# A change to a kernel

A Trainium2 kernel in raw Bass. Each change is traced through the code before it is run; then its result is given, and at the end why.

## The inputs

From the reference program:

~~~python
kernel_name = 'mk_vit_tower_cls_d1_tok_img256_r4_d1f86f'
~~~

The reference program's inputs, by name, type and shape:

~~~text
x: float32 [64, 64, 64, 1]
cls_tok: float32 [1, 1, 64]
L0_tok_p_w: float32 [3, 32]
L0_tok_p_b: float32 [32]
L0_tok_fw1: float32 [4, 32, 32, 12, 12, 2]
L0_tok_fw2: float32 [4, 32, 32, 12, 12, 2]
L0_tok_w_w: float32 [4, 32, 32]
L0_tok_w_b: float32 [4, 32]
L0_tok_bn_g: float32 [4, 32]
L0_tok_bn_b: float32 [4, 32]
L0_tok_q_w: float32 [32, 1]
L0_tok_q_b: float32 [1]
L0_attn_kln_weight: float32 [8, 1, 8]
L0_attn_kln_bias: float32 [8, 1, 8]
L0_attn_vln_weight: float32 [8, 1, 8]
L0_attn_vln_bias: float32 [8, 1, 8]
L0_ffn_router_w: float32 [8, 64]
L0_ffn_w1: float32 [8, 64, 64]
L0_ffn_b1: float32 [8, 64]
L0_ffn_w2: float32 [8, 64, 64]
L0_ffn_b2: float32 [8, 64]
~~~

## The kernel

This version passes the check below. Parts that the changes do not touch are left out, as marked.

~~~python
import numpy as np
import concourse.bass as bass
from concourse import mybir
from contextlib import ExitStack
BATCH, SIDE, CHANNELS, LAYERS = 64, 64, 32, 4
KX_HALF, KY = 12, 12
KX = 2 * KX_HALF
KYH = KY // 2
POSITIONS = SIDE * SIDE
SAMPLES = BATCH * POSITIONS
QUAD = 4
QUADS = BATCH // QUAD
FEATURE_ROWS = 3
PASSES = LAYERS - 1
RING = 6
BN_EPS = 1e-5
HEADS, HEAD_DIM = 8, 8
DIM = HEADS * HEAD_DIM
EXPERTS = 8
TOKENS = SIDE + 1
LN_EPS = 1e-5
SLOTS = BATCH // 2 + 1
GRID_LINE = np.linspace(0.0, 1.0, SIDE, dtype=np.float32)
GRID_SPREAD = float(np.mean((GRID_LINE.astype(np.float64) - 0.5) ** 2))
# ... lines 25 to 66 left out
def shape_tables():
# ... lines 68 to 82 left out
    line = np.tile(GRID_LINE - np.float32(0.5), (128, 1))
    picks = np.tile(np.repeat(np.eye(EXPERTS, dtype=np.float32), 64, axis=1), (3, 1))
    falling = np.tile(np.arange(EXPERTS, 0, -1, dtype=np.float32), (128, 1))
# ... lines 86 to 88 left out
def tower_kernel(nc, images, p_rows, p_cols, mode_w, conv_w, conv_t, layer_cols, q_cols, cls_tok, head_rows,
# ... lines 90 to 94 left out
    ALU = mybir.AluOpType
    ACT = mybir.ActivationFunctionType
    AX = mybir.AxisListType
    dram = lambda name, shape: nc.dram_tensor(name, shape, fp32, kind="Internal").ap()
    maps_d = dram("maps", [PASSES, QUADS, 128, POSITIONS])
    mixed_d = dram("mixed_modes", [2 * KX, KYH, CHANNELS, 2 * BATCH])
    half_d = dram("half_inverse", [KY * 2, 4, 16, BATCH * CHANNELS])
# ... lines 102 to 105 left out
    with ctx:
        def sem(name):
            return ctx.enter_context(nc.semaphore(name))
        def sems(name, n=2):
            return [sem(f"{name}{i}") for i in range(n)]
        SMALL_R = 2560
        ARENA = 53032 - 2 * POSITIONS - SMALL_R
        with nc.sbuf_tensor("inputs", [128, 2 * POSITIONS], fp32) as inputs:
            pass
        inputs_r = ctx.enter_context(nc.sbuf_tensor("inputs_r", [128, 2 * POSITIONS], fp32r))
        small_r = ctx.enter_context(nc.sbuf_tensor("small_r", [128, SMALL_R], fp32r))
        arena = ctx.enter_context(nc.sbuf_tensor("arena", [128, ARENA], fp32))
        ps = ctx.enter_context(nc.psum_tensor("ps", [128, 8, 512], fp32))
        view = lambda at, n: arena[:, at:at + n]
        A_MODES = 0
        A_RING = A_MODES + BATCH * KY * KX_HALF
        A_OUT = A_RING + RING * 768
        A_P = A_OUT + 2 * POSITIONS
        A_G = A_P + POSITIONS
        A_YT = A_G + 2 * 2048
        A_STAGE = A_YT + 2048
        A_SMALL = 37200
# ... lines 128 to 143 left out
        first_map = view(A_OUT, POSITIONS)
        part = view(A_OUT + POSITIONS, 48 * CHANNELS).rearrange("p (k c) -> p k c", c=CHANNELS)
        spect = view(A_G, 576)
        expand = view(A_G + 576, BATCH * CHANNELS)
# ... lines 148 to 158 left out
        def take(n):
            top[0] += n
            return view(top[0] - n, n)
# ... lines 162 to 167 left out
        MASKS = 128 + 128 + 32 + 64 + 8 + 32 + 3 + 64
# ... lines 169 to 196 left out
        SCRATCH = top[0]
# ... lines 198 to 219 left out
        g_in = sems("g_in")
        map_st = sems("map_st")
        a_full, a_free = sems("a_full"), sems("a_free")
        h_turned, y_full, y_turned = sem("h_turned"), sem("y_full"), sem("y_turned")
# ... lines 224 to 231 left out
        COLS = SLOTS * DIM
        MAPS = (BATCH // 2) * DIM
        TCOLS = SLOTS * 128
# ... lines 235 to 249 left out
        def take_r(n):
            used[0] += n
            return inputs_r[:, used[0] - n:used[0]]
        def take_in(n):
            used[0] += n
            return inputs[:, used[0] - n:used[0]]
# ... lines 256 to 281 left out
        J_CT = J_UP + 12
        J_OUT = J_CT + 3
        SPREAD = tuple((c, min(1024, TCOLS - c)) for c in range(0, TCOLS, 1024))
        GROUPS = ((0, 8), (8, 8))
        tok_st = sems("tok_st", len(GROUPS))
        NORMED = ((BATCH // 2, 1), *((2 * a, 2 * n) for a, n in GROUPS))
        PARTS = ((0, 2048), (2048, 2048), (4096, 128))
        def bank(k):
            return 4 * (k % 2)
        def wait_full(eng, k):
            eng.wait_ge(job_full[k % 2], k // 2 + 1)
        def wait_evacuated(eng, k):
            eng.wait_ge(job_ev[k % 2], k // 2 + 1)
        LATE = 10
        LATE_TABLES = 1
        LAYER_TABLES = 5 * LAYERS + 5 + QUAD
        def sync_constants(sp):
            sp.dma_start(as_slots(h0)[:, BATCH // 2, :], cls_tok.broadcast_to([128, DIM])).then_inc(cls_in, 16)
        def sync_late_constants(sp):
            for i in range(2):
                rows = slice(64 * i, 64 * i + 64)
                sp.dma_start(router[rows], router_t).then_inc(tok_in, 16)
                sp.dma_start(w1[rows].rearrange("p (e f) -> p e f", e=EXPERTS), w1_t).then_inc(tok_in, 16)
            sp.dma_start(w2, w2_rows).then_inc(tok_in, 16)
            sp.dma_start(b1, b1_cols).then_inc(tok_in, 16)
            sp.dma_start(picks[0:24], picks_d).then_inc(tok_in, 16)
            for i in range(3):
                sp.dma_start(b2[8 * i:8 * i + 8], b2_rows).then_inc(tok_in, 16)
        def group_load(sp, c):
            quad, n = GROUPS[c]
            sp.dma_start(as_slots(h0)[:, 2 * quad:2 * (quad + n), :],
                         tok_d[QUAD * quad:QUAD * (quad + n)].rearrange("(s e) r (u y) -> (e r u) s y", e=2, y=DIM))\
              .then_inc(tok_st[c], 16)
        def sync_tokens(sp):
            o = as_slots(dev)
            for i in range(2):
                sp.wait_ge(out_ready, i + 1)
                for e in range(2):
                    sp.dma_start(out[32 * i + e:32 * i + 32:2, 1:TOKENS, :].rearrange("s t d -> t s d"),
                                 o[64 * e:64 * e + 64, 16 * i:16 * i + 16, :]).then_inc(stored, 16)
            sp.wait_ge(out_ready, 3)
            sp.dma_start(out[:, 0, :], o[0:BATCH, BATCH // 2, :]).then_inc(stored, 16)
            sp.wait_ge(stored, 80)
        def spans(a, n):
            return slice(a, a + n), slice(HEADS * a, HEADS * (a + n))
        def first_root(act, i):
            sl, hd = spans(*NORMED[i // 2])
            which, step = i % 2, i + 1
            act.wait_ge(ln_sum, step)
            if which == 0:
                nc.scalar.activation(s3[:, sl], s2[:, sl], ACT.Sqrt, bias=eps_col, scale=1.0 / DIM)\
                    .then_inc(ln_root, 1)
            else:
                nc.scalar.activation(g3[:, hd], g2[:, hd], ACT.Sqrt, bias=0.0, scale=1.0 / (HEAD_DIM - 1))\
                    .then_inc(ln_root, 1)
        def scalar_tokens(act):
            def evac(k, dst, rows, width):
                wait_full(act, k)
                src = ps[0:rows, bank(k):bank(k) + 4, :].rearrange("p b n -> p (b n)")[:, 0:width]
                return nc.scalar.copy(dst, src)
            def last_root(i, a, n):
                act.wait_ge(ln_sum, 2 * len(NORMED) + 1 + i)
                nc.scalar.activation(s3[:, a:a + n], s2[:, a:a + n], ACT.Sqrt, bias=eps_col, scale=1.0 / DIM)\
                    .then_inc(ln_root, 1)
# ... lines 346 to 355 left out
            def gelu(p):
                for i, (at, n) in enumerate(PARTS):
                    k = J_UP + 3 * p + i
                    wait_full(act, k)
                    src = ps[:, bank(k):bank(k) + 4, :].rearrange("p b n -> p (b n)")[:, 0:n]
                    nc.scalar.activation(hid[p][:, at:at + n], src, ACT.Gelu, bias=b1[:, p:p + 1])\
                        .then_inc(job_ev[k % 2], 1)
# ... lines 363 to 368 left out
        def tensor_tokens(pe):
            def begin(k):
                pe.wait_ge(job_ev[k % 2], k // 2)
            def cols(k, rows, width):
                return ps[rows, bank(k):bank(k) + 4, :].rearrange("p b n -> p (b n)")[:, 0:width]
            def turn(k, tiles, source, rows):
                begin(k)
                for i, t in enumerate(tiles):
                    last = nc.tensor.transpose(cols(k, rows, 2048)[:, 128 * i:128 * i + 128], source[:, t, :],
                                               ident)
                last.then_inc(job_full[k % 2], 1)
# ... lines 380 to 431 left out
            for t in range(SLOTS):
                for i, part in enumerate((rth, rtl)):
                    last = nc.tensor.matmul(cols(J_LOG, slice(0, 128), 264)[:, 8 * t:8 * t + 8],
                                            n2r[:, 128 * t:128 * t + 128], part, start=(i == 0), stop=(i == 1))
            last.then_inc(job_full[J_LOG % 2], 1)
            def up(p):
                for i, (at, n) in enumerate(PARTS):
                    k = J_UP + 3 * p + i
                    begin(k)
                    for j, part in enumerate((w1h, w1l)):
                        for c in range(0, n, 512):
                            w = min(512, n - c)
                            last = nc.tensor.matmul(ps[:, bank(k) + c // 512, 0:w], part[:, 128 * p:128 * p + 128],
                                                    n2r[:, at + c:at + c + w], start=(j == 0), stop=(j == 1))
                    last.then_inc(job_full[k % 2], 1)
# ... lines 447 to 453 left out
            def second_layer(k, step, c, width, parts, first, last_one):
                weights, tokens = step
                for i, (at, n) in enumerate(parts):
                    last = nc.tensor.matmul(ps[64 * i:64 * i + 64, bank(k) + c, 0:width], weights,
                                            tokens[:, at + width * c:at + width * c + width], start=first,
                                            stop=last_one)
                return last
# ... lines 461 to 464 left out
            for p in range(EXPERTS // 2):
                for j, (at, n) in enumerate(SPREAD):
# ... lines 467 to 475 left out
                    if j < 4:
                        if p == 0:
                            for i, bias in enumerate(biases):
                                second_layer(J_OUT, bias, j, 512, PARTS[0:2], i == 0, False)
                        else:
                            pe.wait_ge(spread_ev, len(SPREAD) * p)
                            second_layer(J_OUT, experts[p - 1], j, 512, PARTS[0:2], False, False)
# ... lines 483 to 532 left out
        def vector_chain(dve, links):
            def link(ins):
                links[0] += 1
                ins.then_inc(vchain, 1)
                dve.wait_ge(vchain, links[0])
            for i, (a, n) in enumerate(NORMED):
                if i:
                    dve.wait_ge(tok_st[i - 1], 16)
                else:
                    dve.wait_ge(cls_in, 16)
                    dve.wait_ge(late_in, 16 * LATE_TABLES)
# ... lines 544 to 546 left out
            for whole, high, low in ((w1, w1h, w1l), (router, rth, rtl)):
                nc.vector.tensor_copy(high, whole).then_inc(parted, 1)
                dve.wait_ge(parted, 1 if whole is w1 else 3)
                nc.vector.tensor_tensor(low, whole, high.bitcast(fp32), ALU.subtract).then_inc(parted, 1)
            heads = lambda n: head_mask[0:64].unsqueeze(1).broadcast_to([64, n, DIM])
# ... lines 552 to 561 left out
            def last_norm(i, a, n):
                x3, d3, q3 = (as_slots(t)[:, a:a + n, :] for t in (h1, dev, sq))
                at = slice(DIM * a, DIM * (a + n))
                wide = lambda t: t[:, a:a + n].unsqueeze(2).broadcast_to([128, n, DIM])
                link(nc.vector.reduce_sum(s1[:, a:a + n], x3, AX.X))
                link(nc.vector.tensor_scalar(s4[:, a:a + n], s1[:, a:a + n], 1.0 / DIM, None, ALU.mult))
                link(nc.vector.tensor_tensor(d3, x3, wide(s4), ALU.subtract))
                link(nc.vector.tensor_tensor(sq[:, at], dev[:, at], dev[:, at], ALU.mult))
                nc.vector.reduce_sum(s2[:, a:a + n], q3, AX.X).then_inc(ln_sum, 1)
                dve.wait_ge(ln_root, 2 * len(NORMED) + 1 + i)
                link(nc.vector.reciprocal(s4[:, a:a + n], s3[:, a:a + n]))
                nc.vector.tensor_tensor(as_slots(n2)[:, a:a + n, :], d3, wide(s4), ALU.mult).then_inc(n2_ready, 1)
            def attended(k, at):
                wait_full(dve, k)
                nc.vector.tensor_tensor(h1[:, at:at + 1024], ps[:, bank(k):bank(k) + 2, :]
                                        .rearrange("p b n -> p (b n)"), hsum[:, at:at + 1024], ALU.add)\
                    .then_inc(job_ev[k % 2], 1)
                wait_evacuated(dve, k)
            attended(J_ATT, 0)
            last_norm(0, 0, 16)
            attended(J_ATT2, 1024)
            last_norm(1, 16, 16)
            link(nc.vector.tensor_copy(h1[:, MAPS:COLS], hsum[:, MAPS:COLS]))
            wait_full(dve, J_CLST)
            nc.vector.tensor_tensor(h1[0:BATCH, MAPS:COLS], hsum[0:BATCH, MAPS:COLS], ps[0:64, bank(J_CLST), 0:64],
                                    ALU.add).then_inc(job_ev[J_CLST % 2], 1)
            wait_evacuated(dve, J_CLST)
            last_norm(2, 32, 1)
            for i, (k, (at, n)) in enumerate(zip((J_N2T, J_N2T2, J_N2C), PARTS)):
                dve.wait_ge(n2_high, i + 1)
                src = ps[64:128, bank(k):bank(k) + 4, :].rearrange("p b n -> p (b n)")[:, 0:n]
                nc.vector.tensor_tensor(n2r[64:128, at:at + n], src, n2r[64:128, at:at + n].bitcast(fp32),
                                        ALU.subtract).then_inc(job_ev[k % 2], 1)
            wait_full(dve, J_LOG)
            e3 = lambda t: t.rearrange("p (s e) -> p s e", e=EXPERTS)
            wide = lambda t: t.unsqueeze(2).broadcast_to([128, SLOTS, EXPERTS])
            fall = falling.unsqueeze(1).broadcast_to([128, SLOTS, EXPERTS])
            logits = ps[:, bank(J_LOG), 0:SLOTS * EXPERTS]
            link(nc.vector.reduce_max(s1, e3(logits), AX.X))
            nc.vector.tensor_tensor(e3(g1), e3(logits), wide(s1), ALU.subtract).then_inc(job_ev[J_LOG % 2], 1)
            wait_evacuated(dve, J_LOG)
            dve.wait_ge(exp_out, 1)
            link(nc.vector.reduce_sum(s1, e3(g2), AX.X))
            link(nc.vector.reciprocal(s2, s1))
            link(nc.vector.tensor_tensor(e3(g1), e3(g2), wide(s2), ALU.mult))
            link(nc.vector.reduce_max(s1, e3(g1), AX.X))
            first, other, key = e3(h0[:, 0:264]), e3(h0[:, 264:528]), e3(h0[:, 528:792])
            second, flag = e3(h0[:, 792:1056]), e3(h0[:, 1056:1320])
            link(nc.vector.tensor_tensor(flag, e3(g1), wide(s1), ALU.is_equal))
            link(nc.vector.tensor_tensor(key, flag, fall, ALU.mult))
            link(nc.vector.reduce_max(s2, key, AX.X))
            link(nc.vector.tensor_tensor(first, key, wide(s2), ALU.is_equal))
            link(nc.vector.scalar_tensor_tensor(out=other, in0=first, scalar=-2.0, in1=e3(g1), op0=ALU.mult,
                                                op1=ALU.add))
            link(nc.vector.reduce_max(s3, other, AX.X))
            link(nc.vector.tensor_tensor(flag, other, wide(s3), ALU.is_equal))
            link(nc.vector.tensor_tensor(key, flag, fall, ALU.mult))
            link(nc.vector.reduce_max(s2, key, AX.X))
            link(nc.vector.tensor_tensor(second, key, wide(s2), ALU.is_equal))
            link(nc.vector.tensor_tensor(flag, first, second, ALU.add))
            link(nc.vector.tensor_tensor(key, flag, e3(g1), ALU.mult))
            link(nc.vector.tensor_tensor(s4, s1, s3, ALU.add))
            link(nc.vector.tensor_scalar(s4, s4, 1e-12, None, ALU.max))
            link(nc.vector.reciprocal(s2, s4))
            link(nc.vector.tensor_tensor(flag, key, wide(s2), ALU.mult))
            def three(value, rest, half, outs):
                link(nc.vector.tensor_copy(half, value))
                link(nc.vector.tensor_copy(outs[0], half))
                link(nc.vector.tensor_tensor(rest, value, half, ALU.subtract))
                link(nc.vector.tensor_copy(half, rest))
                link(nc.vector.tensor_copy(outs[1], half))
                link(nc.vector.tensor_tensor(rest, rest, half, ALU.subtract))
                link(nc.vector.tensor_copy(outs[2], rest))
            three(flag, key, e3(n1[:, 0:132].bitcast(bf16)), [comb3[:, :, 8 * i:8 * i + 8] for i in range(3)])
            three(b2[0:24], n1[0:24, 132:196], n1[0:24, 196:228].bitcast(bf16), [t[0:24] for t in b2p])
            nc.vector.tensor_copy(pick[0:24], picks[0:24]).then_inc(split_ready, 1)
            nc.vector.tensor_tensor(hsum, h1, n2, ALU.add).then_inc(n2_ready, 1)
            for i in (0, 2):
                k, (at, n) = J_CT + i, PARTS[i]
                wait_full(dve, k)
                src = ps[0:24, bank(k):bank(k) + 4, :].rearrange("p b n -> p (b n)")[:, 0:n]
                nc.vector.tensor_copy(combt[0:24, at:at + n], src).then_inc(job_ev[k % 2], 1)
            for p in range(EXPERTS // 2):
                for j, (at, n) in enumerate(SPREAD):
                    step = len(SPREAD) * p + j
                    dve.wait_ge(spread_full, step + 1)
                    b = bank(J_OUT + 1) + 2 * (step % 2)
                    src = ps[:, b:b + 2, :].rearrange("p b n -> p (b n)")[:, 0:n]
                    nc.vector.tensor_tensor(hid[p][:, at:at + n], hid[p][:, at:at + n], src, ALU.mult)\
                        .then_inc(spread_ev, 1)
            dve.wait_ge(n2_ready, 4)
            wait_full(dve, J_OUT + 2)
            turned = ps[:, bank(J_OUT + 2):bank(J_OUT + 2) + 4, :].rearrange("p b (t h d) -> p h (b t) d", h=2, d=DIM)
            for i in range(2):
                here = slice(1024 * i, 1024 * i + 1024)
                nc.vector.tensor_tensor(as_slots(dev[:, here]), turned[:, i], as_slots(hsum[:, here]), ALU.add)\
                    .then_inc(out_ready, 1)
            wait_full(dve, J_OUT + 3)
            nc.vector.tensor_tensor(dev[:, MAPS:COLS], ps[:, bank(J_OUT + 3), 0:64], hsum[:, MAPS:COLS], ALU.add)\
                .then_inc(out_ready, 1)
        def layout(l):
            return l % 2
        SETS = {}
        order = []
        for q in range(QUADS + 1):
            for h in range(2):
                if q < QUADS:
                    order.append(("out", q, h))
                if q:
                    order.append(("next", q - 1, h))
        for i, key in enumerate(order):
            SETS[key] = i
        PER_PASS = len(order)
        def set_of(l, kind, q, h):
            return PER_PASS * l + SETS[kind, q, h]
        def quad_of(l, q):
            return QUADS * l + q
        def slot_use(l, q):
            return QUADS // 2 * l + q // 2
        def mode_of(l, ky):
            return KY * l + ky
        def stores_before(l):
            return 16 * QUADS * l
        def mix_order(l):
            steps = []
            for p in range(KYH):
                steps += [("mix", 2 * p), ("mix", 2 * p + 1)]
                if p and l < PASSES and p < KYH - 1:
                    steps.append(("inverse", p - 1))
            if l < PASSES:
                steps += [("sums", 0), ("inverse", KYH - 2), ("norm", 0), ("inverse", KYH - 1)]
            else:
                steps += [("sums", 0), ("norm", 0)]
            return steps
        def staged(l, batch):
            return (1 if batch % 2 == 0 else 0) + 2 * l + batch // 2
        def inverse_evac(copy, ky, g):
            return copy(xhalf[ky % 2].rearrange("p (g b h o) -> p g h b o", g=2, h=2, o=16)[:, g],
                        ps[:, 6:8, :].rearrange("p h (o b) -> p h b o", o=16))
        block = ctx.enter_context(nc.Block())
        @block.sync
        def _(sp):
            for dst, src in ((img[0:BATCH, :], images), (fy.rearrange("p h n -> p (h n)"), fy_d), (fx, fx_d),
                             (masks, masks_d), (p0, p_rows[0:1, :].broadcast_to([128, 32]))):
                sp.dma_start(dst, src).then_inc(tables_in, 16)
            for j in range(QUAD):
                sp.dma_start(pcol[32 * j:32 * j + 32, :], p_cols).then_inc(tables_in, 16)
            sp.wait_ge(zeroed, 4)
            for row in (BATCH, 96):
                sp.dma_start(img[row:row + FEATURE_ROWS, :], grids_d).then_inc(grids_in, 16)
            sp.dma_start(prow[BATCH:BATCH + FEATURE_ROWS, :], p_rows[1:4, :]).then_inc(grids_in, 16)
            def features(u):
                for row in (0, 64):
                    sp.dma_start(img[row:row + 32, :], images[32 * u:32 * u + 32, :]).then_inc(f_in[u], 16)
            sp.wait_ge(img_turned, 1)
            sp.wait_ge(gam_ready, 1)
            sp.wait_ge(squared, 1)
            features(0)
            sp.dma_start(img[32:32 + FEATURE_ROWS, :], grids_d).then_inc(f_in[0], 16)
            for s in range(2):
                sp.wait_ge(spread_ev_0[s], 8)
            for j in range(QUAD):
                for r in range(2):
                    for m in range(2):
                        at = 144 * (2 * r + m)
                        dst = modes_run[64 * m + 32 * r:64 * m + 32 * r + 32, 32:64]\
                            .rearrange("p (q j) t n -> p j q (t n)", j=QUAD)[:, j]
                        sp.dma_start(dst, first_stage[1][32 * j:32 * j + 32, :, at:at + 144]).then_inc(first_st, 16)
            sp.wait_ge(f_low, 1)
            features(1)
            HEAD = 4 * QUAD * CHANNELS
            def store_columns(ky, a, b, done):
                sp.dma_start(half_d[2 * ky:2 * ky + 2].rearrange("r x g n -> (r x g) n")[:, a:b],
                             xhalf[ky % 2][:, a:b]).then_inc(done, 16)
            def store_modes(l, p):
                sp.wait_ge(mix_ev, mode_of(l, 2 * p + 1) + 1)
                for m in range(2):
                    for ri in range(2):
                        k = ri * KX + m * KX_HALF
                        sp.dma_start(mixed_d[k:k + KX_HALF, p, :, :].rearrange("k o n -> o k n"),
                                     mixed[p % 2][64 * m + 32 * ri:64 * m + 32 * ri + 32]
                                     .rearrange("o (k n) -> o k n", n=2 * BATCH)).then_inc(mix_st[p % 2], 16)
            def bring_back(l, p):
                sp.wait_ge(mix_st[p % 2], 64 * (KYH // 2 * l + p // 2 + 1))
                if p >= 2:
                    sp.wait_ge(ix_full, 2 * mode_of(l, 2 * (p - 2) + 1) + 2)
                for h in range(2):
                    sp.dma_start(kxin[p % 2][64 * h:64 * h + 48].rearrange("k (o n) -> k o n", o=16),
                                 mixed_d[:, p, 16 * h:16 * h + 16, :]).then_inc(kx_in[p % 2], 16)
            def store_inverse(l, ky):
                for g in range(2):
                    sp.wait_ge(ix_ev[g], mode_of(l, ky) + 1)
                if ky < KY - 1:
                    store_columns(ky, 0, 2048, ix_st[ky % 2])
                else:
                    store_columns(ky, 0, HEAD, ix_head)
            def input_load(l, q, h):
                sp.dma_start(half(h_in[q % 2], h), maps_d[l - 1, q, :, 2048 * h:2048 * h + 2048])\
                  .then_inc(ld[q % 2][h], 16)
            def g_load(q):
                for x in range(4):
                    sp.dma_start(gtile[q % 2][24 * x:24 * x + 24], half_d[:, x, :, 128 * q:128 * q + 128])\
                      .then_inc(g_in[q % 2], 16)
            def mix(l):
                for p in range(KYH):
                    store_modes(l, p)
                    if p == 0 and l:
                        for q in range(2):
                            sp.wait_ge(map_st[q], stores_before(l))
                            for h in range(2):
                                input_load(l, q, h)
                    bring_back(l, p)
                    if p:
                        for ky in (2 * p - 2, 2 * p - 1):
                            store_inverse(l, ky)
                for ky in (KY - 2, KY - 1):
                    store_inverse(l, ky)
                sp.wait_ge(ix_st[0], 16 * KYH * (l + 1))
                sp.wait_ge(ix_st[1], 16 * (KYH * (l + 1) - 1))
                sp.wait_ge(ix_head, 16 * (l + 1))
                g_load(0)
                store_columns(KY - 1, HEAD, 2048, ix_st[1])
                sp.wait_ge(ix_st[1], 16 * KYH * (l + 1))
                g_load(1)
            def layer_pass(l):
                for q in range(QUADS):
                    for h in range(2):
                        for pair in range(2):
                            sp.wait_ge(a_free[pair], set_of(l, "out", q, h) + 1)
                        if l < PASSES - 1 or q < QUADS - 2:
                            sp.dma_start(maps_d[l, q, :, 2048 * h:2048 * h + 2048], half(h_out[q % 2], h))\
                              .then_inc(map_st[q % 2], 16)
                        if l and q + 2 < QUADS:
                            input_load(l, q + 2, h)
                    if q + 2 < QUADS:
                        g_load(q + 2)
            for l in range(PASSES):
                mix(l)
                layer_pass(l)
            FIRST = (QUADS - 2, QUADS - 1)
            CONSUMED = [*FIRST, *range(QUADS - 2)]
            def stream_load(k):
                sp.dma_start(stream[k % 6], maps_d[PASSES - 1, CONSUMED[k]]).then_inc(stream_in[k % 6], 16)
            for s in range(2):
                sp.wait_ge(map_st[s], stores_before(PASSES) - 32)
            for pair in range(2):
                sp.wait_ge(a_full[pair], PER_PASS * PASSES)
            stream_load(2)
            stream_load(3)
            sp.wait_ge(x2_full, mode_of(LAYERS - 1, KY - 1) + 1)
            stream_load(4)
            stream_load(5)
            sp.wait_ge(pm_ev, 2)
            sync_constants(sp)
            for k in range(6, QUADS):
                sp.wait_ge(fin_full, k - 5)
                stream_load(k)
            sp.wait_ge(fin_full, QUADS)
            sync_late_constants(sp)
            for g in range(4):
                sp.wait_ge(bank_ev, g + 1)
                for h in range(2):
                    sp.dma_start(tok_d[:, 2 * g + h, :], lines[64 * h:64 * h + 64, 512 * g:512 * g + 512])\
                      .then_inc(line_st, 16)
            sp.wait_ge(line_st, 16 * 8)
            for c in range(len(GROUPS)):
                group_load(sp, c)
            sync_tokens(sp)
        @block.gpsimd
        def _(pool):
            def weights(l, ky):
                pool.dma_start(ring[ky % RING].rearrange("p k n -> p (k n)"), mode_w[l, ky])\
                    .then_inc(w_in[ky % RING], 16)
            def negate(l, ky):
                pool.wait_ge(w_in[ky % RING], 16 * (KY // RING * l + ky // RING + 1))
                for m in range(2):
                    w = ring[ky % RING][64 * m + 32:64 * m + 64, :, 0:32]
                    nc.gpsimd.tensor_scalar(w, w, -1.0, None, ALU.mult).then_inc(signed, 1)
            pool.wait_ge(zeroed, 3)
            for l in range(LAYERS):
                for j in range(QUAD):
                    pool.dma_start(wbd[l][32 * j:32 * j + 32, 32 * j:32 * j + 32], conv_w[l]).then_inc(layer_in, 16)
                if l == 0:
                    for dst, src in ((fyt.rearrange("p h n -> p (h n)"), fyt_d),
                                     (fx2.rearrange("p l r n -> p (l r n)"), fx2_d), (ix, ix_d), (iy[0:96, :], iy_d),
                                     (qcols, q_cols)):
                        pool.dma_start(dst, src).then_inc(layer_in, 16)
                pool.dma_start(lcols[l], layer_cols[l]).then_inc(layer_in, 16)
            for j in range(QUAD):
                pool.dma_start(wbd_t[32 * j:32 * j + 32, 32 * j:32 * j + 32], conv_t).then_inc(layer_in, 16)
            pool.dma_start(hrows.rearrange("p (a d) -> p a d", a=4),
                           head_rows.unsqueeze(0).broadcast_to([128, 4, DIM])).then_inc(late_in, 16)
            for ky in range(RING):
                weights(0, ky)
            for s in range(2):
                pool.wait_ge(spread_ev_0[s], 4)
            for j in range(QUAD):
                for r in range(2):
                    for m in range(2):
                        at = 144 * (2 * r + m)
                        dst = modes_run[64 * m + 32 * r:64 * m + 32 * r + 32, 0:32]\
                            .rearrange("p (q j) t n -> p j q (t n)", j=QUAD)[:, j]
                        pool.dma_start(dst, first_stage[0][32 * j:32 * j + 32, :, at:at + 144])\
                            .then_inc(modes_st[0], 16)
            for ky in range(RING):
                negate(0, ky)
            def place(l, batch):
                pool.wait_ge(xs_ev, 2 * quad_of(l, 4 * batch + 3) + 2)
                if batch == 0:
                    pool.wait_ge(x2_full, mode_of(l, KY - 1) + 1)
                for t in range(2):
                    for j in range(2):
                        for r in range(2):
                            for m in range(2):
                                src = stage[batch % 2][64 * t + 32 * j:64 * t + 32 * j + 32]\
                                    .rearrange("p q (s a n) -> p (q s) a n", s=2, n=72)[:, :, 2 * r + m, :]
                                dst = modes_run[64 * m + 32 * r:64 * m + 32 * r + 32, 16 * batch:16 * batch + 16, t]\
                                    .rearrange("p (q j) n -> p j q n", j=2)[:, j]
                                pool.dma_start(dst, src).then_inc(modes_st[batch % 2], 16)
            for l in range(LAYERS):
                for ky in range(KY):
                    pool.wait_ge(mix_full, mode_of(l, ky) + 1)
                    if ky + RING < KY:
                        weights(l, ky + RING)
                        if ky:
                            negate(l, ky + RING - 1)
                    else:
                        if ky + RING == KY:
                            negate(l, KY - 1)
                        if l + 1 < LAYERS:
                            weights(l + 1, ky + RING - KY)
                if l + 1 < LAYERS:
                    for ky in range(RING):
                        negate(l + 1, ky)
                    for batch in range(QUADS // 4):
                        place(l, batch)
            pool.wait_ge(pm_ev, 1)
            for k in range(4):
                pool.dma_start(proj_d[:, 0:8192].rearrange("i (b k n) -> k i b n", k=4, n=512)[k],
                               packed[32 * k:32 * k + 4, 0:2048].rearrange("i (b n) -> i b n", n=512))\
                    .then_inc(pm_st, 16)
            pool.wait_ge(pm_ev, 2)
            for k in range(2):
                pool.dma_start(proj_d[:, 8192 + 512 * k:8704 + 512 * k], packed[32 * k:32 * k + 4, 2048:2560])\
                    .then_inc(pm_st, 16)
            pool.wait_ge(pm_st, 16 * 6)
            for i in range(4):
                m, ri = i // 2, i % 2
                row = 24 * ri + 12 * m
                pool.dma_start(kx_last[row:row + 12].rearrange("k (y b) -> k y b", b=BATCH),
                               proj_d[i].rearrange("(y k b) -> k y b", y=KY, k=KX_HALF)).then_inc(kl_in, 16)
            pool.wait_ge(xl_ev, 1)
            pool.dma_start(line_d.rearrange("(y r) x g b -> (r x g) y b", r=2),
                           x_last.rearrange("p (y b) -> p y b", b=BATCH)).then_inc(xl_st, 16)
            pool.wait_ge(xl_st, 16)
            for x in range(4):
                pool.dma_start(g_last[24 * x:24 * x + 24], line_d[:, x]).then_inc(gl_in, 16)
        @block.scalar
        def _(act):
            act.wait_ge(tables_in, 16 * 9)
            act.wait_ge(zeroed, 5)
            nc.scalar.activation(inputs[0:BATCH, 0:POSITIONS], img[0:BATCH], ACT.Square, accum_out=square_sum[0:BATCH])\
                .then_inc(squared, 1)
            for h in range(2):
                act.wait_ge(part_full, h + 1)
                for ri in range(2):
                    src = ps[0:64, 2 * h:2 * h + 2, 0:384].rearrange("p b (c n) -> p n b c", c=4)
                    last = nc.scalar.copy(part[64 * ri:64 * ri + 64, :, 16 * h:16 * h + 16:2]
                                          .rearrange("p k (b c) -> p k b c", c=4), src[:, 48 * ri:48 * ri + 48])
                last.then_inc(part_a, 1)
            by_run = spect.rearrange("p (a t y k) -> p t y a k", a=4, t=2, y=KYH)
            def spect_part(copy, h):
                src = ps[:, 4 + h, 0:288].rearrange("p (y t a k) -> p t y a k", t=2, a=4, k=KX_HALF)
                for t in range(2):
                    last = copy(by_run[:, t, 3 * h:3 * h + 3], src[:, t])
                return last
            act.wait_ge(spect_full, 1)
            spect_part(nc.scalar.copy, 0).then_inc(spect_a, 1)
            def first_evac(copy, q):
                return copy(first_stage[q // 8][:, q % 8].rearrange("p (r n) -> p r n", r=2),
                            ps[:, 4 + 2 * (q % 2):6 + 2 * (q % 2), 0:288])
            for q in range(0, QUADS, 2):
                act.wait_ge(spread_full_0, q + 1)
                first_evac(nc.scalar.copy, q).then_inc(spread_ev_0[0], 1)
            def features_high(u):
                act.wait_ge(f_in[u], 48 if u == 0 else 32)
                act.wait_ge(squared, 1)
                nc.scalar.copy(feats[u], img).then_inc(f_high, 1)
            features_high(0)
            act.wait_ge(conv_exp, 1)
            nc.scalar.copy(exphigh, expconv).then_inc(exp_high, 1)
            def mixed_target(l, ky):
                if l < PASSES:
                    return mixed[ky // 2 % 2].rearrange("p (h k e b) -> p e h k b", h=2, e=2, b=BATCH)[:, ky % 2]
                return last_modes[:, ky].rearrange("p (h k b) -> p h k b", h=2, b=BATCH)
            def mix(l):
                for what, n in mix_order(l):
                    if what == "mix":
                        i = mode_of(l, n)
                        act.wait_ge(mix_full, i + 1)
                        if n >= 4 and l < PASSES:
                            act.wait_ge(x2_ev, i - 3)
                            if n % 2 == 0:
                                act.wait_ge(mix_st[n // 2 % 2], 64 * (KYH // 2 * l + n // 4))
                        if n == 0 and 0 < l < PASSES:
                            for s in range(2):
                                act.wait_ge(map_st[s], stores_before(l))
                            act.wait_ge(h_turned, 2 * QUADS * l)
                        src = ps[:, 2 * (n % 2):2 * (n % 2) + 2, 0:384]
                        nc.scalar.copy(mixed_target(l, n), src.rearrange("p h (k b) -> p h k b", b=BATCH))\
                            .then_inc(mix_ev, 1)
                        act.wait_ge(mix_ev, i + 1)
                        nc.scalar.activation(src, src, ACT.Square, accum_out=sums_oo[:, n:n + 1] if n else unused)\
                            .then_inc(mix_sq, 1)
                        if l == 0 and n == 3:
                            features_high(1)
                    elif what == "inverse":
                        for ky in (2 * n, 2 * n + 1):
                            if l == 0 and ky == 0:
                                act.wait_ge(exp_low, 1)
                            act.wait_ge(ix_full, 2 * mode_of(l, ky) + 1)
                            act.wait_ge(ix_st[ky % 2], 16 * (KYH * l + n))
                            inverse_evac(nc.scalar.copy, ky, 0).then_inc(ix_ev[0], 1)
                    elif what == "norm":
                        act.wait_ge(var_ready, l + 1)
                        nc.scalar.activation(root, var, ACT.Sqrt, bias=eps_col).then_inc(root_ready, 1)
            def relu(l, q, h):
                if q >= 2:
                    act.wait_ge(map_st[q % 2], 32 * slot_use(l, q))
                    act.wait_ge(h_turned, 2 * quad_of(l, q - 2) + 2)
                for pair in range(2):
                    act.wait_ge(a_full[pair], set_of(l, "out", q, h) + 1)
                    nc.scalar.activation(half(h_out[q % 2], h)[:, 1024 * pair:1024 * pair + 1024],
                                         ps[:, 2 * pair:2 * pair + 2, :].rearrange("p b n -> p (b n)"), ACT.Relu,
                                         bias=shift[l], scale=scale[l]).then_inc(a_free[pair], 1)
            def square(l, q, h):
                for pair in range(2):
                    act.wait_ge(a_full[pair], set_of(l, "next", q, h) + 1)
                    src = ps[:, 2 * pair:2 * pair + 2, :]
                    i = 4 * q + 2 * h + pair
                    nc.scalar.activation(src, src, ACT.Square, accum_out=sums_x2[:, i:i + 1])\
                        .then_inc(a_free[pair], 1)
            def modes_evac(l, q, b):
                batch = q // 4
                if q % 4 == 0 and b == 0 and batch >= 2:
                    act.wait_ge(modes_st[batch % 2], 256 * staged(l, batch))
                act.wait_ge(xs_full, 2 * quad_of(l, q) + b + 1)
                nc.scalar.copy(stage[batch % 2][:, q % 4].rearrange("p (a y k) -> p y a k", a=8, y=KYH)
                               [:, 3 * b:3 * b + 3],
                               ps[:, 4 + b, 0:288].rearrange("p (y a k) -> p y a k", y=3, a=8)).then_inc(xs_ev, 1)
            for l in range(PASSES):
                mix(l)
                act.wait_ge(norm_ready, l + 1)
# ... lines 1015 to 1043 left out
        def _(pe):
# ... lines 1045 to 1055 left out
            for ky in range(KY):
                last = nc.tensor.matmul(ps[:, 4 + ky // 6, 48 * (ky % 6):48 * (ky % 6) + 48],
                                        part[:, 4 * ky:4 * ky + 4, :].rearrange("p j c -> p (j c)"), fx,
                                        start=True, stop=True)
            last.then_inc(spect_full, 1)
# ... lines 1061 to 1082 left out
            def mode_products(l, ky):
# ... lines 1084 to 1088 left out
                for turn in range(2):
# ... lines 1090 to 1096 left out
                    if turn:
                        last.then_inc(mix_full, 1)
                    elif i:
                        pe.wait_ge(x2_ev, i)
                    for m in range(2):
# ... lines 1102 to 1107 left out
            def inverse(l, p):
                pe.wait_ge(kx_in[p % 2], 32 * (KYH // 2 * l + p // 2 + 1))
                rows = kxin[p % 2].rearrange("k (o e b) -> k e o b", e=2, b=BATCH)
                for e in range(2):
                    i = mode_of(l, 2 * p + e)
                    for g in range(2):
                        pe.wait_ge(ix_ev[1 - g], i + g)
                        for h in range(2):
                            last = nc.tensor.matmul(ps[:, 6 + h, :], ix[64 * h:64 * h + 48, :],
                                                    rows[64 * h:64 * h + 48, e, :, 32 * g:32 * g + 32], start=True,
                                                    stop=True)
                        last.then_inc(ix_full, 1)
            def sums(l):
                pe.wait_ge(cols_ready, l + 1)
                nc.tensor.matmul(ps[:, 4, 0:2], average, cols2, start=True, stop=True).then_inc(cols_full, 1)
            def mix(l):
                if l == 0:
                    pe.wait_ge(modes_st[0], 256)
                    pe.wait_ge(first_st, 256)
                    pe.wait_ge(gam_read, 1)
                else:
                    for s in range(2):
                        pe.wait_ge(modes_st[s], 256 * (1 - s + 2 * l))
                        pe.wait_ge(a_free[s], PER_PASS * l)
                    pe.wait_ge(xs_ev, 2 * QUADS * l)
                for what, n in mix_order(l):
                    if what == "mix":
                        mode_products(l, n)
                    elif what == "inverse":
                        inverse(l, n)
                    elif what == "sums":
                        sums(l)
            def free_pair(l, kind, q, h, pair):
                if SETS[kind, q, h]:
                    pe.wait_ge(a_free[pair], set_of(l, kind, q, h))
                else:
                    pe.wait_ge(mix_sq, mode_of(l, KY - 1) + 1)
            def blocks32(w, source, h, pair, last_one):
                for x in range(4):
                    for r in (2 * pair, 2 * pair + 1):
                        rows = slice(32 * r, 32 * r + 32)
                        at = 2048 * h + 512 * x
                        last = nc.tensor.matmul(ps[32 * x:32 * x + 32, r, :], w[rows, 32 * r:32 * r + 32],
                                                source[rows, at:at + 512], start=True, stop=last_one)
                return last
            def out_set(l, q, h):
# ... lines 1154 to 1156 left out
                if l:
                    for pair in range(2):
                        free_pair(l, "out", q, h, pair)
                        blocks32(wbd[l], h_in[s], h, pair, False)
                else:
                    for pair in range(2):
                        free_pair(l, "out", q, h, pair)
                    if q in (0, 8) and h == 0:
                        pe.wait_ge(exp_low, 1)
                        pe.wait_ge(f_low, q // 8 + 1)
# ... lines 1167 to 1173 left out
                for b in range(4):
                    for n in range(2):
                        if layout(l):
                            for x in range(4):
                                last = nc.tensor.matmul(ps[32 * x:32 * x + 32, b, 256 * n:256 * n + 256],
                                                        gtile[s][0:96, 4 * x + 2 * h + n, 32 * b:32 * b + 32],
                                                        iy[0:96, :], start=False, stop=(n == 1))
                        else:
                            last = nc.tensor.matmul(ps[:, b, 256 * n:256 * n + 256],
                                                    gtile[s][0:96, 4 * b + 2 * h + n, :], iy[0:96, :], start=False,
# ... lines 1184 to 1186 left out
            def next_set(l, q, h):
                for pair in range(2):
                    free_pair(l, "next", q, h, pair)
                    blocks32(wbd[l + 1], h_out[q % 2], h, pair, True).then_inc(a_full[pair], 1)
            def y_transform(l, q, yh):
# ... lines 1192 to 1196 left out
                for x in range(4):
                    for r in range(4):
                        rows = slice(32 * r, 32 * r + 32)
                        here = turned[rows, 2048 * yh:2048 * yh + 2048]
                        if layout(l):
                            src = here.rearrange("p (h j e x c) -> p h e x j c", h=2, j=4, e=2, c=32)[:, x // 2, x % 2]
                        else:
                            src = here.rearrange("p (h g n) -> p g h n", h=2, g=4)[:, x]
                        last = nc.tensor.matmul(ps[32 * x:32 * x + 32, 4 + r, :], fyt[rows, yh, :], src,
# ... lines 1206 to 1208 left out
            def x_transform(l, q, b):
                pe.wait_ge(y_turned, 2 * quad_of(l, q) + 2)
                for y in range(3 * b, 3 * b + 3):
                    for r in range(2):
                        for t in range(2):
                            ky = 2 * y + t
                            at = 64 * (KY * r + ky)
                            last = nc.tensor.matmul(ps[64 * t:64 * t + 64, 4 + b, 96 * (y - 3 * b):96 * (y - 3 * b) + 96],
                                                    spectra[:, at:at + 64], fx2[:, layout(l), r, :], start=(r == 0),
                                                    stop=(r == 1))
                last.then_inc(xs_full, 1)
            for l in range(PASSES):
                mix(l)
                for q in range(QUADS + 1):
# ... lines 1223 to 1251 left out
            CONSUMED = [QUADS - 2, QUADS - 1, *range(QUADS - 2)]
            for k, q in enumerate(CONSUMED):
                if k >= 2:
                    pe.wait_ge(stream_in[k % 6], 16 * ((k - 2) // 6 + 1 if k % 6 >= 2 else k // 6))
                for g in range(4):
                    for h in range(2):
# ... lines 1258 to 1278 left out
        def _(dve):
            links = [0]
            def link(ins):
                links[0] += 1
                ins.then_inc(vchain, 1)
                dve.wait_ge(vchain, links[0])
# ... lines 1285 to 1305 left out
            for h in range(2):
                dve.wait_ge(part_full, h + 1)
                for ri in range(2):
                    src = ps[64:128, 2 * h:2 * h + 2, 0:384].rearrange("p b (c n) -> p n b c", c=4)
                    last = nc.vector.tensor_copy(part[64 * ri:64 * ri + 64, :, 16 * h + 1:16 * h + 16:2]
                                                 .rearrange("p k (b c) -> p k b c", c=4), src[:, 48 * ri:48 * ri + 48])
                last.then_inc(part_v, 1)
# ... lines 1313 to 1330 left out
            def first_evac(q):
                dve.wait_ge(spread_full_0, q + 1)
                nc.vector.tensor_copy(first_stage[q // 8][:, q % 8].rearrange("p (r n) -> p r n", r=2),
                                      ps[:, 4 + 2 * (q % 2):6 + 2 * (q % 2), 0:288]).then_inc(spread_ev_0[1], 1)
# ... lines 1335 to 1345 left out
            def features_low(u):
                dve.wait_ge(f_high, u + 1)
                tt(feats[u][64:128], img[64:128], feats[u][64:128].bitcast(fp32), ALU.subtract).then_inc(f_low, 1)
# ... lines 1349 to 1363 left out
            def of_mode(l, ky):
                if l < PASSES:
                    return mixed[ky // 2 % 2].rearrange("p (h k e b) -> p e h k b", h=2, e=2, b=BATCH)[:, ky % 2]
                return last_modes[:, ky].rearrange("p (h k b) -> p h k b", h=2, b=BATCH)
            def mode_sums(l, ky):
# ... lines 1369 to 1372 left out
                if ky == 0:
                    buf = spectra if l < PASSES else turned
                    held, own = (buf[:, at:at + 768].rearrange("p (h k b) -> p h k b", h=2, b=BATCH)
                                 for at in (0, 768))
# ... lines 1377 to 1398 left out
            def norm_sums(l):
# ... lines 1400 to 1408 left out
                if l:
                    link(tt(r3, zero_sum, skip_sum, ALU.subtract))
                link(tt(r1, r3 if l else zero_sum, real, ALU.mult))
                link(stt(out=r3, in0=r1, scalar=1.0 / POSITIONS, in1=x2_sum, op0=ALU.mult, op1=ALU.add))
                stt(out=cols2[:, 0:1], in0=r2, scalar=2.0 / POSITIONS, in1=r3, op0=ALU.mult, op1=ALU.add)\
                    .then_inc(cols_ready, 1)
            def norm(l):
                dve.wait_ge(cols_full, l + 1)
                link(ts(mean, ps[:, 4, 1:2], float(QUAD) / SAMPLES, None, ALU.mult))
                link(ts(t2, ps[:, 4, 0:1], float(QUAD) / SAMPLES, None, ALU.mult))
                ts(var, t2, 0.0, None, ALU.max).then_inc(var_ready, 1)
                link(tt(t4, mean, lcols[l][:, 0:1], ALU.add))
                link(tt(t2, lcols[l][:, 0:1], t4, ALU.subtract))
                dve.wait_ge(root_ready, l + 1)
                link(nc.vector.reciprocal(inv, root))
                link(tt(scale[l], inv, lcols[l][:, 1:2], ALU.mult))
                link(stt(out=shift[l], in0=scale[l], scalar=t2, in1=lcols[l][:, 2:3], op0=ALU.mult, op1=ALU.add))
                dve.sem_inc(norm_ready, 1)
            def mix(l):
                for what, n in mix_order(l):
                    if what == "mix":
                        mode_sums(l, n)
                        if l == 0 and n == 3:
                            features_low(1)
                    elif what == "inverse":
                        for ky in (2 * n, 2 * n + 1):
                            dve.wait_ge(ix_full, 2 * mode_of(l, ky) + 2)
                            dve.wait_ge(ix_st[ky % 2], 16 * (KYH * l + n))
                            inverse_evac(nc.vector.tensor_copy, ky, 1).then_inc(ix_ev[1], 1)
                    elif what == "sums":
                        norm_sums(l)
                    else:
                        norm(l)
            def turn_map(l, q, h):
                n = quad_of(l, q)
                for pair in range(2):
                    dve.wait_ge(a_free[pair], set_of(l, "out", q, h) + 1)
                if n:
                    dve.wait_ge(y_full, n)
                src = half(h_out[q % 2], h).rearrange("p (b u y) -> p b u y", u=2, y=32)
                dst = turned.rearrange("p (u h b c) -> p h b u c", u=2, h=2, c=32)[:, h]
                nc.vector.transpose(dst, src).then_inc(h_turned, 1)
            def turn_spectra(l, q):
# ... lines 1452 to 1455 left out
                for e in range(2):
                    if layout(l):
                        src = ps[:, 4:8, :].rearrange("p b n -> p (b n)")\
                            .rearrange("p (u s e c) -> p e c u s", e=2, s=2, c=32)[:, e]
                    else:
                        src = ps[:, 4 + e:8:2, :].rearrange("p s (x c) -> p c x s", c=32)
                    dst = spectra.rearrange("p (k e c) -> p e c k", e=2, c=32)[:, e]
                    nc.vector.transpose(dst, src).then_inc(y_turned, 1)
            for l in range(PASSES):
                mix(l)
                for q in range(QUADS + 1):
# ... lines 1467 to 1483 left out
INPUTS = ["images", "p_rows", "p_cols", "mode_w", "conv_w", "conv_t", "layer_cols", "q_cols", "cls_tok", "head_rows",
          "router_t", "w1_t", "b1_cols", "w2_rows", "b2_rows", "fy", "fx", "fyt", "fx2", "ix", "iy", "grids", "masks",
          "picks"]
def laid_out(x, cls_tok, L0_tok_p_w, L0_tok_p_b, L0_tok_fw1, L0_tok_fw2, L0_tok_w_w, L0_tok_w_b, L0_tok_bn_g,
# ... lines 1488 to 1496 left out
    layer_cols = np.tile(cols, (1, QUAD, 1))
    q_cols = np.stack([np.tile(a(L0_tok_q_w)[:, 0], QUAD), np.tile(a(L0_tok_q_b), 128)], axis=1)
# ... lines 1499 to 1510 left out
def kernel(**inputs):
# ... lines 1512 to 1516 left out
    for name in INPUTS:
        array = np.ascontiguousarray(laid[name])
        arrays[f"in_{name}"] = array
        args.append(nc.dram_tensor(f"in_{name}", array.shape, mybir.dt.from_np(array.dtype), kind="ExternalInput").ap())
    out = nc.dram_tensor("out_tokens", (BATCH, TOKENS, DIM), mybir.dt.float32, kind="ExternalOutput").ap()
# ... lines 1522 to 1525 left out
~~~

## The check

Each version is built for the chip and then run in the instruction-level simulator with its race detector on. The run must end, and the outputs must be finite and agree with the reference within bounds. A version can fail by a data race, a semaphore race, a deadlock, NaN or inf, wrong values, a read of memory that it has not written, or a refusal by the build. The simulator fills memory that was never written with NaN and refuses most reads of bytes that still belong to an earlier tile. The race detector takes semaphore waits and drains, with what follows from them, as order. Queue order serves between TensorE's matmuls and transposes, except in the row-tile case below; on another engine it does not order a compute instruction's write after an earlier compute instruction's read, whatever the distance. It also counts as data races, when nothing orders them, two engines on one PSUM bank and 32-partition quadrant, reads included; two matmuls from different row tiles of one tiling mode into one bank and quadrant; and two Pool instructions in which different Q7 cores both read or both write the same 16 partitions, the cores being counted from each operand's start partition. A wait on an engine's compute instruction covers its earlier compute instructions. Most reads of SBUF or PSUM bytes last written under another tensor's name are refused, padding included.

## Change 1, to the kernel above

~~~diff
--- before.py
+++ after.py
@@ -768,8 +768,6 @@
                     if p == 0 and l:
                         for q in range(2):
                             sp.wait_ge(map_st[q], stores_before(l))
-                            for h in range(2):
-                                input_load(l, q, h)
                     bring_back(l, p)
                     if p:
                         for ky in (2 * p - 2, 2 * p - 1):
@@ -793,6 +791,10 @@
                               .then_inc(map_st[q % 2], 16)
                         if l and q + 2 < QUADS:
                             input_load(l, q + 2, h)
+                        elif l + 1 < PASSES and q + 2 >= QUADS:
+                            if h == 0:
+                                sp.wait_ge(map_st[q % 2], stores_before(l) + 32)
+                            input_load(l + 1, q + 2 - QUADS, h)
                     if q + 2 < QUADS:
                         g_load(q + 2)
             for l in range(PASSES):
~~~

### Trace

1. Hunk 1 deletes `input_load(l, q, h)` from sync's `mix(l)` at `p == 0`; the wait on `map_st[q]` stays. Hunk 2 adds a branch to `layer_pass(l)`: for l = 0, 1 and q = 14, 15 it waits for `map_st[q % 2]` at `stores_before(l) + 32` when h = 0, then loads `maps_d[l, q - 14]` into `half(h_in[q % 2], h)`, raising `ld[q % 2][h]` by 16.

2. Are all loads still made once? For l = 0, q = 0..13 both branches are false; q = 14, 15 load quads 0, 1 of layer 1. For l = 1, q = 0..13 load q + 2, and q = 14, 15 load quads 0, 1 of layer 2. For l = 2 the last two quads load nothing. Each `ld` semaphore sees the same sequence of increments as before.

3. Is the DRAM source written? Each quad adds 32 to its parity's `map_st`. At l = 0, q = 14 the wait is for 32. ScalarE's `relu(0, 14, h)` has already waited for `32 * slot_use` = 224, and sync has waited for its `a_free`. Relu of quad 2 waits for 32 before the next store on that parity exists, so 32 means both halves of quad 0. For l = 1 it is 288, again quad 0 or 1 of that pass. The Trainium skill on DMA says that only the full increment shows that data landed; that is met here. No ambiguous increment, and no deadlock, since the value is already past.

4. Is the destination free in pass 1? `blocks32(wbd[l], h_in[s], h, ...)` reads `at = 2048 * h + 512 * x`, contiguous half h. Sync waits for both `a_free` counts of `("out", q, h)` first. Relu of that set follows `a_full`, hence the matmuls. Quads 14 and 15 of pass 1 are safe.

5. And in pass 0? There `out_set` waits for `f_low` at `q // 8 + 1`, so it uses `feats[q // 8]`. `feats[u]` is copied from `img`, spans 4096 columns and is bitcast to fp32, so it is an fp32r tile. `small_r` has 2560 columns; only `inputs_r`, with 8192, holds such tiles. The two feats fill it. `h_in`, two fp32r-side maps of 4096, needs the same room: the arena's 42280 columns from A_OUT on are given to h_out, P, G, YT and stage. The defining lines are left out; sizes point to h_in[i] and feats[i] sharing bytes.

6. q = 14 writes h_in[0], that is feats[0], last read at q = 7: closed under that mapping. q = 15 writes h_in[1], that is feats[1], which quads 8 to 15 read.

7. Which columns does `out_set(0, 15, h)` read of feats[1]? The inverse part uses `gtile[s][0:96, 4 * b + 2 * h + n, :]` into bank b, columns 256n. Group g covers 4 lines of 64, so bank b of half h holds lines 16b + 8h to 16b + 8h + 7, positions 1024b + 512h onward. Is this natural order? The end stores `lines[..., 512 * g:...]` to `tok_d[:, 2 * g + h, :]`, eight lines per entry in token order: line 16g + 8h. It agrees. `img` is loaded from `images` and `grids_d` in whole rows. The feature matmul and `laid_out` lines are left out, but adding to the same positions from natural-order rows needs columns 1024b + 512h.

8. So h = 0 reads columns 0-511, 1024-1535, 2048-2559, 3072-3583; h = 1 reads 512-1023, 1536-2047, 2560-3071, 3584-4095. A map half, by relu and blocks32, is contiguous: h = 0 is 0-2047.

9. At l = 0, q = 15, h = 0 sync waits for `a_free[pair]` at `set_of(0, "out", 15, 0) + 1`. The set order is out(15,0), next(14,0), out(15,1), next(14,1). Nothing orders out(15,1) before the load. The load writes 0-2047 of feats[1]; TensorE reads 512-1023 and 1536-2047 for out(15,1). The `map_st[1]` wait for 32 concerns old stores and adds no order.

10. Did the old placement order this? The load followed `store_modes(1, 0)`, which waits for `mix_ev` of layer 1's mode 1, after TensorE's pass 0. That wait goes with the removed lines. The h = 1 load at q = 15 follows out(15,1) and is fine.

11. Weighing: counts, source data and pass 1 close. The q = 15, h = 0 load in pass 0 overlaps features still to be read, with no order on any schedule. The forecast is a data race between that DMA write and TensorE's reads; wrong values could follow from it but the detector comes first. The remaining doubt is the unprinted aliasing and column choice.

Verdict before the run: it fails with a data race (chance of passing: 17 in 100).

### Result

The version failed with a data race.

~~~text
RaceCondition: Single-core race (core 0)
READ(inputs_r) without proper synchronization with prior op WRITE(inputs) that updates ld_b0 to 16, but this READ only waited on ld_b0 >= 0. The prior op is SDMA packets on HWDGE queue of SP (qSPDynamicHW) engines 0,1,2,3,4,5,6,7,8,9,10,11,12,13,14,15 (#179 on engine 0).
Prior Instruction I-346 :  SP DMACopy wait:S[map_st1]>=32 out=[dt.float32@inputs_set+4096:[[8192, 128], [1, 2048]]] in=[dt.float32@maps_set+524288:[[4096, 128], [1, 2048]]] queue=qSPDynamicHW mode=Copy oob_is_err=True cce_op=AluOpType.bypass single_packet=False ant_dge_precooked=True  update:S[ld_b0]+=16
Current Instruction I-5707 :  PE Matmult wait:S[a_free1]>=60 out=[dt.float32@ps_set:[[4096, 128], [1, 512]]] in=[dt.float32r@inputs_r_set+4608:[[8192, 128], [1, 512]], dt.float32r@small_r_set+896:[[2560, 128], [1, 128]]] start_tensor_calc=True stop_tensor_calc=False tile_size=(128, 128) tile_position=(0, 0) 
~~~

## Trying a fix

Step 9 found this fault. SP's write to `inputs` from 4096, raising `ld_b0` to 16, is the l = 0, q = 15, h = 0 load; PE's read at 4608 = 4096 + 512, waiting `a_free1` >= 60, belongs to out(15,1), set 60.

~~~diff
--- before.py
+++ after.py
@@ -792,8 +792,8 @@
                         if l and q + 2 < QUADS:
                             input_load(l, q + 2, h)
-                        elif l + 1 < PASSES and q + 2 >= QUADS:
-                            if h == 0:
-                                sp.wait_ge(map_st[q % 2], stores_before(l) + 32)
-                            input_load(l + 1, q + 2 - QUADS, h)
+                        elif l + 1 < PASSES and q + 2 >= QUADS and h == 1:
+                            sp.wait_ge(map_st[q % 2], stores_before(l) + 32)
+                            for side in range(2):
+                                input_load(l + 1, q + 2 - QUADS, side)
                     if q + 2 < QUADS:
                         g_load(q + 2)
~~~

Both loads now follow the `a_free` waits for out(q,1), counts of 61 at l = 0, q = 15, so every feature read of the quad precedes them. Each `ld` semaphore keeps its increments, and the `map_st` waits for 32 and 288 are already ordered by ScalarE's waits. No deadlock arises, since no set of the same pass needs these loads. The remaining risk is an unprinted user of those bytes before the next mix, which the first message could have hidden. Chance of passing: 88 in 100.

The patched version passed the check.

The run confirms that holding both loads until the h = 1 `a_free` waits removes the race and that no hidden fault follows; the patched version was not run on a chip. The patch cures the fault but orders more than needed: at l = 0, q = 14 and in pass 1, the h = 0 load gives up its overlap with the quad's h = 1 set. The early prefetch stays.

## Why change 1 failed

A DMA write into a buffer that another engine reads needs a wait that covers the last read of the bytes it replaces; the rule comes from the message and the code's waits. The message words the fault as a read lacking a wait on the load, but the intended order is read first, then overwrite.

The passing kernel issued the load after `store_modes(l, p)`, whose `mix_ev` wait implied that TensorE had left pass 0. A chip would be exposed too: the engines are independent, as the Trainium skill's overview says. Not run on a chip.

The trace in hindsight. The forecast was right, by the real cause. Step 9 decided it, with step 8's interleaved columns and step 10's lost `mix_ev` order. Step 10 is false where it says that the wait "goes with the removed lines": the `mix_ev` wait stays in `store_modes`, and only the load no longer comes after it.

Step 5 is false where it says "the arena's 42280 columns from A_OUT on": 42280 is the whole arena, 53032 - 8192 - 2560. A_OUT is 9216 + 4608 = 13824, which leaves 28456 columns from there.

Steps 5 and 6 guessed the shared bytes from left-out definitions, and step 7 inferred the column choice. The message settles both for the reported pair.

To carry over. When a prefetch into a shared buffer moves into the previous pass, check how each pass reads those bytes: a wait for half h's set frees contiguous half h only if no later set still reads any of those bytes, and here pass 0's feature reads are interleaved.
